# A change to a kernel

A Trainium2 kernel in raw Bass. Each change is traced through the code before it is run; then its result is given, and at the end why.

## The inputs

The reference program's inputs, by name, type and shape:

~~~text
x: float32 [64, 64, 1024]
cond_128: float32 [64, 128]
fside_S_0: float32 [64]
L0_cond_W0: float32 [128, 128]
L0_cond_b0: float32 [128]
L0_cond_W1: float32 [128, 128]
L0_cond_b1: float32 [128]
L0_cond_W2: float32 [128, 8]
L0_cond_b2: float32 [8]
L0_cond_weight: float32 [8, 64, 64, 1]
L0_cond_bias_k: float32 [8, 64]
L0_ffn_weight: float32 [1024, 1024]
L0_ffn_bias: float32 [1024]
L1_cond_weight: float32 [64, 16, 9]
L1_cond_c_weight: float32 [64, 128]
L1_ffn_W_q: int32 [1024, 1024]
L1_ffn_scale: float16 [1024, 8]
L1_ffn_zero: float16 [1024, 8]
L1_ffn_bias: float16 [1024]
~~~

## The kernel

This version passes the check below. Parts that the changes do not touch are left out, as marked.

~~~python
import concourse.bass as bass
from concourse import mybir
from contextlib import ExitStack
def adaln_ffn_kernel(nc, x, cond, fside, cw0, cb0, cw1, cb1, cw2, cb2, cwk, cbk,
                     f0w, f0b, convw, ctxw, f1q, f1s, f1z, f1b, out):
    fp32, bf16, fp16 = mybir.dt.float32, mybir.dt.bfloat16, mybir.dt.float16
    i32, i16 = mybir.dt.int32, mybir.dt.int16
    ALU, ACT, AX = mybir.AluOpType, mybir.ActivationFunctionType, mybir.AxisListType
    B, C, L = x.shape
    P = 128
    T = B * C // P
    NB = P // C
    K = cwk.shape[0]
    D = cond.shape[1]
    CG, TAPS = convw.shape[1], convw.shape[2]
    G = C // CG
    R8 = P // CG
    S = L // R8
    PAD = TAPS // 2
    KT = L // P
    NG = f1s.shape[1]
    H = 512
    Q4 = H // 2
    BG = NB * G
    SW = S + 2
    FP8_MAX, FP8_STEP = 448.0, 2.0 ** 20
    FP8_LEAST = 1.5 * 2.0 ** -6 * FP8_STEP
    assert (T, KT, R8, S, BG, D, L) == (32, 8, 8, 128, 8, P, 2 * H)
    x_t = x.rearrange("(t b) c l -> t (b c) l", b=NB)
    out_t = out.rearrange("(t b) c l -> t (b c) l", b=NB)
    ctx = ExitStack()
    with ctx:
        def sb(name, shape, dt):
            return ctx.enter_context(nc.sbuf_tensor(name, shape, dt))
        def sem(name):
            return ctx.enter_context(nc.semaphore(name))
        split_d = nc.dram_tensor("split_rows", (2, P, R8 * SW * 2), fp16, kind="Internal").ap()
        Y = sb("Y", [P, T * L], fp32)
        f0T = sb("f0T", [P, KT, L], bf16)
        f1T = sb("f1T", [P, KT, L], fp16)
        work = sb("work", [P, 9232], fp32)
        fixed = sb("fixed", [P, L], fp32)
        small = sb("small", [P, L], fp16)
        taps16 = sb("taps16", [P, 2, 2, G, R8, CG], fp16)
        consts = sb("consts", [P, 176], fp32)
        ident = sb("ident", [P, P], fp32)
        stat = sb("stat", [P, 48], fp32)
        def slot(n, k=1):
            return Y[:, n * L:(n + k) * L]
        def slot_dyn(t):
            return Y[:, bass.ds(t * L, L)]
        def mix_src(h, par, b):
            rows = pair[h][par * C:(par + 1) * C, :]
            return rows.rearrange("p (m c t b) -> p b t c m", m=2, c=KC // 2, t=T)[:, b]
        def mix_dst(h, par, b):
            rows = mixw[b * C:(b + 1) * C, :, b * C:(b + 1) * C]
            return rows.rearrange("p t (h c m o) -> p h o t c m", h=2, c=KC // 2, m=2)[:, h, par]
        def held(eng, value):
            return value if isinstance(value, int) else eng.snap(value)
        def w0c(r):
            return fixed[:, (r % 2) * H:(r % 2 + 1) * H].bitcast(bf16)
        def w1i(n):
            return (slot(16 + n) if n < 5 else work[:, (n * L):(n + 1) * L]).bitcast(i32)
        def last_raw(h):
            return work[:, (5 + h) * L + H:(6 + h) * L]
        def w1c(n):
            at = (8 * L, 7 * L, W0_SLOT, W0_SLOT, W0_SLOT + 1, 8 * L, 5 * L, 6 * L)[n]
            words = slot(at)[:, n % 2 * H:(n % 2 + 1) * H] if 2 <= n < 5 else work[:, at:at + H]
            return words.bitcast(fp16)
        mixw = work[:, 0:T * P].rearrange("p (t m) -> p t m", t=T)
        KC = P // K
        KF = C * C // KC
        KR = K * KC
        wkf = work[0:KR, 5 * L:5 * L + KF]
        attM = work[0:KR, 6 * L:6 * L + KC * B].rearrange("p (c b) -> p c b", c=KC)
        idle_rows = f1T[:, 0, 0:H]
        wide_taps = f0T[:, 0, 0:CG * R8 * 4].bitcast(fp32).rearrange("p (c j) -> p c j", c=CG)
        tapsf = slot(21)
        taps_rows = slot(22).rearrange("p (w c r) -> p w c r", w=R8, c=CG)
        mlp = slot(23)
        W0_SLOT = 24
        w0f = slot(W0_SLOT, 8).rearrange("p (r l) -> p r l", r=R8)
        wz = [work[:, 4096 + n * H:4096 + (n + 1) * H].bitcast(bf16) for n in range(2)]
        mw0, mw1 = mlp[:, 0:128], mlp[:, 128:256]
        emb, ctw = mlp[0:B, 256:384], mlp[:, 384:512]
        embT, ctwT = mlp[:, 512:576], mlp[:, 576:704]
        h0T, h1T = mlp[:, 704:768], mlp[:, 768:832]
        mw2 = mlp[:, 832:840]
        attR = mlp[0:B, 840:840 + KR]
        own_c = mlp[0:KR, 996:996 + KC]
        rowb = mlp[0:1, 976:984]
        mb0, mb1 = (f0T[0:1, R8 - 2, n * 2 * P:(n + 1) * 2 * P].bitcast(fp32) for n in range(2))
        ex = mlp[0:B, 986:994]
        fcol = mlp[:, 994:995]
        convraw = work[:, 9088:9088 + CG * TAPS].rearrange("p (c k) -> p c k", c=CG)
        mbk2 = f0T[0:KR, R8 - 1, 0:2 * P].bitcast(fp32)
        zs = small[:, 7 * P:8 * P]
        zero_of = lambda n: zs[:, n:KT * NG:KT]
        scale_of = lambda n: zs[:, KT * NG + n:2 * KT * NG:KT]
        zst = f0T[0:KT, 4:6, :].bitcast(fp16)
        expo = [work[:, n * H:(n + 1) * H].bitcast(bf16) for n in range(2)]
        qn = [work[:, L + n * H:L + (n + 1) * H].bitcast(bf16) for n in range(2)]
        qT = [work[:, 2 * L + n * H:2 * L + (n + 1) * H].bitcast(bf16).rearrange("p (k m) -> p k m", k=KT)
              for n in range(2)]
        wsum = work[:, 3 * L:4 * L]
        o = 4 * L
        split = work[:, o:o + R8 * SW].bitcast(fp16).rearrange("p (r s e) -> p r s e", r=R8, e=2)
        o += R8 * SW
        skewed = work[:, o - R8 * SW:o + 2].bitcast(fp16).rearrange("p (u q) -> p u q", u=2)[:, :, 0:R8 * SW]\
            .rearrange("p u (r s e) -> p u r s e", r=R8 // 2, e=2)
        convin = work[:, o:o + BG * SW].bitcast(fp16).rearrange("p (g s e) -> p g s e", g=BG, e=2)
        o += BG * SW
        y1s = [work[:, o + n * L:o + (n + 1) * L].bitcast(fp16).rearrange("p (e k m) -> p e k m", e=2, k=KT)
               for n in range(2)]
        NS = 3 * TAPS
        NC = NS + 2
        shifted = work[0:NC, o:o + L]
        b1_row = work[0:1, o + L:o + L + H].bitcast(fp16)
        b1_wide = fixed[0:1, :]
        assert o + 2 * L <= 8704
        ctxcol = consts[:, 0:T]
        window = consts[:, 32:32 + 2 * R8]
        windowp = consts[:, 48:72].bitcast(fp16).rearrange("p (u e) -> p e u", e=3)
        windowc = consts[:, 48:72].bitcast(fp16)
        tapcols = consts[:, 84:84 + 2 * NC]
        tapsum, tapsum2 = tapcols[:, 0:NS:3], tapcols[:, 1:NS:3]
        combT = work[0:NC, 8704:8704 + 2 * P]
        aggcol = consts[:, 144:144 + T]
        beside = [[(0, 1), (1, 1)], [(2, 1)]]
        cycle_groups = [[(3, 2), (5, 2)], [(7, 2), (9, 2)], [(11, 2), (13, 2)], [(15, 2), (17, 2)], [(19, 2), (21, 2)],
                        [(23, 2), (25, 1)], [(26, 2), (28, 1)], [(29, 2), (31, 0), (31, 1)]]
        groups = [g for c in beside + cycle_groups for g in c]
        NGRP = len(groups)
        amax_t = stat[:, 0:NGRP]
        part_max, w_part = stat[:, 40:41], stat[:, 33:34]
        w_rows = stat[:, 20:20 + R8]
        x_inv, w_inv = stat[:, 36:37], stat[:, 37:38]
        x_mul, w_mul = stat[:, 38:39], stat[:, 39:40]
        acc_neg = stat[:, 42:43]
        x_wide = consts[:, 80:81]
        nmax, rsum, rinv = stat[0:B, 43:44], stat[0:B, 44:45], stat[0:B, 45:46]
        gelu_probe = stat[:, 41:42]
        w_all, x_all = stat[0:1, 46:47], stat[0:1, 47:48]
        ones = work[0:1, 8960:8960 + P]
        ident_b = small[:, 0:P].bitcast(bf16)
        ident_h = small[:, P:2 * P]
        pair = [ctx.enter_context(nc.psum_tensor(f"pair{n}", [P, 2 * H], fp32)) for n in range(4)]
        ps = [pair[n // 2][:, (n % 2) * H:(n % 2 + 1) * H] for n in range(8)]
        def turned_taps(q):
            return tapsf[:, q * H:(q + 1) * H].rearrange("p (r f a) -> p f r a", r=R8 // 2, a=CG)
        def taps_part(e, q):
            return taps16[:, e, :, :, 4 * q:4 * q + 4].rearrange("p h g r a -> p (h g) r a")
        ld = {n: sem("ld_" + n) for n in ("emb", "mw0", "mw1", "mw2", "ctw", "mbk", "wk", "fcol", "zs", "b0", "b1",
                                          "convw", "window")}
        ld_w0 = [sem(f"ld_w0_{n}") for n in range(R8)]
        ld_f1 = [sem(f"ld_f1_{n}") for n in range(KT)]
        ld_x = [sem(f"ld_x{n}") for n in range(T)]
        ones_made = sem("ones_made")
        ident_zero = sem("ident_zero")
        mixw_zero = sem("mixw_zero")
        taps_zero = sem("taps_zero")
        window_zero = sem("window_zero")
        windowp_ones = sem("windowp_ones")
        agg_done = sem("agg_done")
        qT_in = [sem(f"qT_in{n}") for n in range(2)]
        ident_made = sem("ident_made")
        ident_cast = sem("ident_cast")
        mlp_mm = sem("mlp_mm")
        mlp_ev = sem("mlp_ev")
        own_made = sem("own_made")
        idle_zero = sem("idle_zero")
        mbk_zero = sem("mbk_zero")
        taps_made = sem("taps_made")
        taps_mm = sem("taps_mm")
        taps_ev = sem("taps_ev")
        taps_split = sem("taps_split")
        mix_mm = sem("mix_mm")
        placed_act = sem("placed_act")
        placed_dve = sem("placed_dve")
        zs_mm = sem("zs_mm")
        zs_ev = sem("zs_ev")
        w1_less = sem("w1_less")
        first_v = sem("first_v")
        first_wide = sem("first_wide")
        first_bits = sem("first_bits")
        first_sum = sem("first_sum")
        first_q = sem("first_q")
        q_turned = sem("q_turned")
        w_red = sem("w_red")
        w_chain = sem("w_chain")
        w_pe = sem("w_pe")
        w_step = sem("w_step")
        w0v = sem("w0v")
        w0v_first = sem("w0v_first")
        w0q = sem("w0q")
        w1d = sem("w1d")
        wT_mm = sem("wT_mm")
        wT_ev = sem("wT_ev")
        mixed = sem("mixed")
        mixed_ev = sem("mixed_ev")
        mixed_red = sem("mixed_red")
        x_pe = sem("x_pe")
        x_step = sem("x_step")
        ctx_done = sem("ctx_done")
        tapsum_red = sem("tapsum_red")
        tapcols_made = sem("tapcols_made")
        tapsum_made = sem("tapsum_made")
        tapsum_mm = sem("tapsum_mm")
        window_parts = sem("window_parts")
        wsum_mm = sem("wsum_mm")
        fixed_ev = sem("fixed_ev")
        shifted_mm = sem("shifted_mm")
        shifted_ev = sem("shifted_ev")
        fixed_mm = sem("fixed_mm")
        b1_cast = sem("b1_cast")
        ld_x2 = [sem(f"ld_x2_{n}") for n in range(2)]
        pads = sem("pads")
        wide_done = sem("wide_done")
        v_done = sem("v_done")
        q_step = sem("q_step")
        q_done = sem("q_done")
        f0_done = sem("f0_done")
        x1_done = sem("x1_done")
        hi_done = sem("hi_done")
        lo_done = sem("lo_done")
        moved_sp = [sem(f"moved_sp{b}") for b in range(NB)]
        moved_pool = [sem(f"moved_pool{b}") for b in range(NB)]
        split_out = sem("split_out")
        split_in = sem("split_in")
        conv_done = sem("conv_done")
        yhi_done = sem("yhi_done")
        ylo_done = sem("ylo_done")
        seeded = sem("seeded")
        f1_done = sem("f1_done")
        res_done = sem("res_done")
        stored = sem("stored")
        turns0 = {3 * r + 9 if r < R8 - 1 else T - 1: r for r in range(R8)}
        turns1 = {3 * n + 10: n for n in range(KT - 2)}
        turn_order = []
        for t in range(T):
            if t in turns0:
                turn_order.append(("w0", turns0[t]))
            if t in turns1:
                turn_order.append(("w1", turns1[t]))
        turn_order += [("w1", KT - 2), ("w1", KT - 1)]
        def turn_at(kind, n):
            return turn_order.index((kind, n))
        def split_row(g):
            return split[g * CG:(g + 1) * CG].rearrange("p r s e -> p (r s e)")
        def conv_row(g):
            return convin[:, g].rearrange("p s e -> p (s e)")
        block = ctx.enter_context(nc.Block())
        @block.sync
        def _(sp):
            row = lambda a: a.rearrange("(a n) -> a n", a=1)
            f0_rows = f0w.rearrange("(r s) l -> s r l", r=R8)
            def load_mixing(t):
                sp.dma_start(slot(t), x_t[t]).then_inc(ld_x[t], 16)
            def load_w0(r):
                sp.dma_start(w0f[:, r, :], f0_rows[:, r, :]).then_inc(ld_w0[r], 16)
            def load_w1(n):
                sp.dma_start(w1i(n), f1q[n * P:(n + 1) * P, :]).then_inc(ld_f1[n], 16)
            sp.dma_start(emb, cond).then_inc(ld["emb"], 16)
            sp.dma_start(mw0, cw0).then_inc(ld["mw0"], 16)
            sp.dma_start(mb0, row(cb0)).then_inc(ld["mw0"], 16)
            for r in range(3):
                load_w0(r)
            load_w0(3)
            load_mixing(0)
            sp.wait_ge(mbk_zero, 1)
            for b in range(NB):
                sp.dma_start(mbk2[0:KR:KC, b * C:(b + 1) * C], cbk).then_inc(ld["mbk"], 16)
            load_w0(4)
            load_w0(5)
            load_mixing(1)
            load_w0(6)
            load_w0(7)
            for z, src in enumerate((f1z, f1s)):
                sp.dma_start(zst[:, z, :], src.rearrange("(n p) g -> n (p g)", p=P)).then_inc(ld["zs"], 16)
            for n in range(7):
                for t in range(2 * n + 1, 2 * n + 3):
                    if t > 1:
                        load_mixing(t)
                if n == 5:
                    sp.wait_ge(mix_mm, 2)
                    sp.wait_ge(mlp_mm, 6)
                load_w1(n)
                if n in (1, 2):
                    r = slice((n - 1) * C, n * C)
                    sp.dma_start(ctw[r, :], ctxw).then_inc(ld["ctw"], 16)
                    sp.dma_start(fcol[r, :], fside.rearrange("(p a) -> p a", a=1)).then_inc(ld["fcol"], 16)
            load_mixing(15)
            sp.wait_ge(taps_split, 4)
            load_mixing(21)
            load_mixing(22)
            for t in range(16, 21):
                sp.wait_ge(w1_less, t - 15)
                load_mixing(t)
            sp.wait_ge(wT_mm, turn_at("w1", 1) + 1)
            load_w1(7)
            sp.wait_ge(ctx_done, 2)
            sp.wait_ge(agg_done, 2)
            load_mixing(23)
            for r in range(R8 - 1):
                sp.wait_ge(w0q, r + 1)
                if r < 2:
                    sp.wait_ge(wT_mm, turn_at("w1", 3 + r) + 1)
                load_mixing(W0_SLOT + r)
            for h in range(2):
                sp.wait_ge(w1_less, 6 + h)
                sp.dma_start(last_raw(h), x_t[T - 1, :, h * H:(h + 1) * H]).then_inc(ld_x[T - 1], 16)
            def load_x(t, n):
                sp.dma_start(slot_dyn(t), x_t[t]).then_inc(ld_x2[n], 16)
            def store(t):
                sp.wait_ge(res_done, 2 * t + 2)
                sp.wait_ge(x_step, 4)
                sp.dma_start(out_t[t], slot_dyn(t)).then_inc(stored, 16)
            def turn_q(t, n):
                sp.wait_ge(q_done, t - 2)
                sp.wait_ge(x_step, 4)
                load_x(t, n)
                sp.dma_start_transpose(out=qT[n], in_=qn[n]).then_inc(qT_in[n], 16)
            def turn(t, n, conv_read):
                both, back = held(sp, 2 * t + 2), held(sp, 16 * t - 16)
                if conv_read is not None:
                    conv_read = held(sp, conv_read)
                sp.wait_ge(lo_done, both)
                sp.dma_start(split_d[n], split.rearrange("p r s e -> p (r s e)")).then_inc(split_out, 16)
                sp.wait_ge(split_out, back)
                if conv_read is not None:
                    sp.wait_ge(conv_done, conv_read)
                sp.dma_start(convin.rearrange("p g s e -> p g (s e)"),
                             split_d[n].rearrange("(g c) (r f) -> (c r) g f", g=BG, r=R8)).then_inc(split_in, 16)
# ... lines 334 to 336 left out
            def move(t):
                sp.wait_ge(lo_done, 2 * t + 2)
                for b in range(NB):
                    if t:
                        sp.wait_ge(conv_done, b + 1)
                    for g in (b * G, b * G + 1):
                        sp.dma_start(conv_row(g), split_row(g)).then_inc(moved_sp[b], 16)
# ... lines 344 to 352 left out
            def phase2(t, n, more):
                store(t - 3)
                turn(t, n, 2 * t)
                if more:
                    turn_q(t + 2, n)
# ... lines 358 to 403 left out
            def times_w1(n):
                pool.wait_ge(zs_ev, 1)
                pool.wait_ge(w1_less, n + 1)
                nc.gpsimd.tensor_tensor(grp(w1c(n)), grp(w1c(n)), wide(scale_of(n)), ALU.mult).then_inc(w1d, 1)
            def round_w0(r):
                if r >= 2:
                    pool.wait_ge(wT_mm, turn_at("w0", r - 2) + 1)
                pool.wait_ge(w_chain, 3 * r + 3)
                nc.gpsimd.tensor_tensor(w0c(r), w0f[:, r, :], wz[r % 2], ALU.subtract).then_inc(w0q, 1)
# ... lines 413 to 484 left out
            def keep_mixed(t):
                for h in range(2 if t == T - 1 else 1):
                    c = slice(h * H, (h + 1) * H) if t == T - 1 else slice(0, L)
                    act.wait_ge(mixed, t + 1 + h)
                    if t == T - 1:
                        act.wait_ge(w0q, R8)
                    nc.scalar.activation(slot(t)[:, c], pair[t % 2][:, c], ACT.Identity, bias=aggcol[:, t:t + 1])\
                        .then_inc(mixed_ev, 1)
            def keep_turned(dst, dt, at):
                act.wait_ge(wT_mm, at + 1)
                pb = ps[4 + at % 2][:, :].bitcast(dt).rearrange("p (k q) -> p k q", k=KT)
                nc.scalar.copy(dst, pb).then_inc(wT_ev, 1)
            def keep_w0(r):
                keep_turned(f0T[:, :, r * P:(r + 1) * P], bf16, turn_at("w0", r))
            def keep_w1(n):
                keep_turned(f1T[:, :, n * P:(n + 1) * P], fp16, turn_at("w1", n))
            def scale_w0(r):
                if r >= 2:
                    act.wait_ge(w0q, r - 1)
                nc.scalar.activation(wz[r % 2], w0f[:, r, :], ACT.Copy, scale=w_mul).then_inc(w0v, 1)
            def scaled(t, n=None):
                if n is None:
                    act.wait_ge(first_q, 6)
                else:
                    act.wait_ge(q_done, t - 3)
                nc.scalar.activation(expo[1 if n is None else n], slot_dyn(t), ACT.Copy, scale=x_wide).then_inc(wide_done, 1)
                nc.scalar.activation(slot_dyn(t), slot_dyn(t), ACT.Copy, scale=x_mul).then_inc(v_done, 1)
            def first_scaled(t):
                for h in range(2):
                    c = slice(h * H, (h + 1) * H)
                    act.wait_ge(x_step, 2)
                    if t == 0:
                        act.wait_ge(first_wide, h + 1)
                    nc.scalar.activation(slot(t)[:, c], slot(t)[:, c], ACT.Copy, scale=x_mul).then_inc(first_v, 1)
            def keep_first_q(t, h):
                pb = ps[(6 if t == 2 else 4) + h][:, 0:H // 2].bitcast(bf16).rearrange("p (k m) -> p k m", k=KT // 2)
                act.wait_ge(q_turned, 2 * t + h + 1)
                if t == 2:
                    act.wait_ge(f0_done, 2)
                nc.scalar.copy(qT[t % 2][:, 4 * h:4 * h + 4, :], pb).then_inc(qT_in[t % 2], 8)
# ... lines 525 to 537 left out
            def first_hi(h):
                act.wait_ge(x1_done, h + 1)
                s = slice(h * S // 2, (h + 1) * S // 2)
                v = slot(0).rearrange("p (s u r) -> p u r s", u=2, r=R8 // 2)
                nc.scalar.copy(skewed[:, :, :, s, 0], v[:, :, :, s]).then_inc(hi_done, 1)
            def yhi(t, n):
                for b in range(NB):
                    act.wait_ge(conv_done, 2 * t + b + 1)
                    nc.scalar.copy(y1s[n][:, 0, :, b * C:(b + 1) * C].rearrange("p r (g a) -> p g r a", g=G),
                                   ps[4 + b][:, :].rearrange("p (g r a) -> p g r a", g=G, r=R8)).then_inc(yhi_done, 1)
            def keep_sums(h):
                act.wait_ge(shifted_mm, h + 1)
                nc.scalar.copy(shifted[0:NS, h * H:(h + 1) * H], ps[h][0:NS, :]).then_inc(shifted_ev, 1)
            def keep_fixed(h):
                c = slice(h * H, (h + 1) * H)
                act.wait_ge(fixed_mm, h + 1)
                nc.scalar.copy(fixed[:, c], ps[2 + h][:, :]).then_inc(fixed_ev, 1)
                act.wait_ge(wsum_mm, h + 1)
                nc.scalar.copy(wsum[:, c], ps[6 + h][:, :]).then_inc(fixed_ev, 1)
# ... lines 557 to 608 left out
            def loop_step(t, n):
                scaled(t + 2, n)
                hi(t)
                yhi(t - 1, 1 - n)
# ... lines 613 to 622 left out
        def round_offset(dve, src, z, mul, step, n0):
            nc.vector.tensor_scalar(z.bitcast(i16), z.bitcast(i16), 0x7F80, 0x0040,
                                    ALU.bitwise_and, ALU.bitwise_or).then_inc(step, 1)
            dve.wait_ge(step, n0 + 1)
            nc.vector.tensor_scalar(z, z, 1.5 * 2.0 ** -6, FP8_STEP, ALU.max, ALU.mult).then_inc(step, 1)
            dve.wait_ge(step, n0 + 2)
            nc.vector.scalar_tensor_tensor(out=src, in0=src, scalar=mul, in1=z, op0=ALU.mult, op1=ALU.add)\
                .then_inc(step, 1)
        @block.vector
        def _(dve):
            def clear_mixw(n):
                nc.vector.memset(mixw[:, n * R8:(n + 1) * R8, :], 0.0).then_inc(mixw_zero, 1)
# ... lines 635 to 642 left out
            def largest_w0(r):
                dve.wait_ge(ld_w0[r], 16)
                nc.vector.tensor_reduce(w_rows[:, r:r + 1], w0f[:, r, :], AX.X, ALU.max,
                                        apply_absolute_value=True).then_inc(w_red, 1)
# ... lines 647 to 660 left out
            def scales(inv, mul, src, step):
                nc.vector.tensor_scalar(inv, src, 1e-12, 1.0 / FP8_MAX, ALU.max, ALU.mult).then_inc(step, 1)
                dve.wait_ge(step, 1)
                nc.vector.reciprocal(mul, inv).then_inc(step, 1)
                dve.wait_ge(step, 2)
            def place_last():
                dve.wait_ge(mixw_zero, 4)
                dve.wait_ge(mix_mm, 2)
                for b in range(NB):
                    ev = nc.vector.tensor_copy(mix_dst(1, 1, b), mix_src(1, 1, b))
                ev.then_inc(placed_dve, 1)
            def largest_mixed(n):
                t, k = groups[n]
                if t < T - 1:
                    dve.wait_ge(mixed_ev, t + k)
                    part = slot(t, k)
                else:
                    dve.wait_ge(mixed_ev, T + k)
                    part = slot(t)[:, k * H:(k + 1) * H]
                nc.vector.tensor_reduce(stat[:, n:n + 1], part, AX.X, ALU.max,
                                        apply_absolute_value=True).then_inc(mixed_red, 1)
            def less_w1(n):
                dve.wait_ge(zs_ev, 1)
                dve.wait_ge(ld_f1[n], 16)
                if 2 <= n < 5:
                    dve.wait_ge(w0q, n // 4 + 1)
                if n == 5:
                    dve.wait_ge(wT_mm, turn_at("w1", 0) + 1)
                if n >= 6:
                    dve.wait_ge(w1_less, n)
                grp = lambda a: a.rearrange("p (g k) -> p g k", g=NG)
                zero = zero_of(n).unsqueeze(2).to_broadcast([P, NG, L // NG])
                nc.vector.tensor_tensor(grp(w1c(n)), grp(w1i(n)), zero, ALU.subtract).then_inc(w1_less, 1)
# ... lines 694 to 714 left out
            for r in range(R8):
# ... lines 716 to 718 left out
                less_w1(r)
                for g in cycle_groups[r]:
                    largest_mixed(groups.index(g))
            dve.wait_ge(mixed_red, NGRP)
# ... lines 723 to 757 left out
            def offset(t, n):
                dve.wait_ge(wide_done, t - 2)
                z = expo[n].bitcast(i16)
                nc.vector.tensor_scalar(z, z, 0x7F80, 0x0040, ALU.bitwise_and, ALU.bitwise_or).then_inc(q_step, 1)
                dve.wait_ge(q_step, 2 * t - 5)
                dve.wait_ge(v_done, t - 2)
                nc.vector.scalar_tensor_tensor(out=slot_dyn(t), in0=expo[n], scalar=FP8_LEAST, in1=slot_dyn(t),
                                               op0=ALU.max, op1=ALU.add).then_inc(q_step, 1)
            def quantise(t, n, ge):
                dve.wait_ge(qT_in[n], ge)
                dve.wait_ge(q_step, 2 * t - 4)
                nc.vector.scalar_tensor_tensor(out=qn[n], in0=expo[n], scalar=FP8_LEAST, in1=slot_dyn(t), op0=ALU.max,
                                               op1=ALU.subtract).then_inc(q_done, 1)
            def residual0(t, n, ge, hs=(0, 1)):
                dve.wait_ge(ld_x2[n], ge)
                for h in hs:
                    dve.wait_ge(f0_done, 2 * t + h + 1)
                    v = Y[:, bass.ds(t * L + h * H, H)]
                    nc.vector.scalar_tensor_tensor(out=v, in0=ps[h][:, :], scalar=acc_neg, in1=v, op0=ALU.mult,
                                                   op1=ALU.add).then_inc(x1_done, 1)
            def first_lo(h):
                dve.wait_ge(hi_done, h + 1)
                s = slice(h * S // 2, (h + 1) * S // 2)
                v = slot(0).rearrange("p (s u r) -> p u r s", u=2, r=R8 // 2)
                nc.vector.tensor_tensor(skewed[:, :, :, s, 1], v[:, :, :, s], skewed[:, :, :, s, 0], ALU.subtract)\
                    .then_inc(lo_done, 1)
            def lo(t):
                v = slot_dyn(t).rearrange("p (s r) -> p r s", r=R8)
                for h in range(2):
                    dve.wait_ge(hi_done, 2 * t + h + 1)
                    r = slice(4 * h, 4 * h + 4)
                    s = slice(h, h + S)
                    nc.vector.tensor_tensor(split[:, r, s, 1], v[:, r, :], split[:, r, s, 0], ALU.subtract)\
                        .then_inc(lo_done, 1)
            def ylo(t, n):
                for b in range(NB):
                    dve.wait_ge(yhi_done, 2 * t + b + 1)
                    part = lambda e: y1s[n][:, e, :, b * C:(b + 1) * C].rearrange("p r (g a) -> p g r a", g=G)
                    nc.vector.tensor_tensor(part(1), ps[4 + b][:, :].rearrange("p (g r a) -> p g r a", g=G, r=R8),
                                            part(0), ALU.subtract).then_inc(ylo_done, 1)
            def residual1(t, h):
                dve.wait_ge(f1_done, 2 * t + h + 1)
                v = Y[:, bass.ds(t * L + h * H, H)]
                nc.vector.tensor_tensor(v, ps[2 + h][:, :], v, ALU.add).then_inc(res_done, 1)
            def seed(t, h, first=False):
                if not first:
                    dve.wait_ge(res_done, 2 * t - 1 + h)
                c = slice(h * H, (h + 1) * H)
                nc.vector.scalar_tensor_tensor(out=ps[2 + h][:, :], in0=wsum[:, c], scalar=ctxcol[:, bass.ds(t, 1)],
                                               in1=fixed[:, c], op0=ALU.mult, op1=ALU.add).then_inc(seeded, 1)
# ... lines 808 to 835 left out
            def step(t, n, ge, more=True):
                residual1(t - 3, 1)
                if more:
                    offset(t + 1, 1 - n)
                    quantise(t + 1, 1 - n, ge if n else ge - 16)
                seed(t - 2, 1)
                residual0(t, n, ge)
                lo(t)
                residual1(t - 2, 0)
                ylo(t - 1, 1 - n)
                seed(t - 1, 0)
# ... lines 847 to 870 left out
        def _(pe):
            mm = nc.tensor.matmul
            def keep_clock(n, cols=P):
                for _ in range(n):
                    mm(ps[7][:, 0:cols], idle_rows[:, 0:P], idle_rows[:, 0:cols], start=True, stop=True)
# ... lines 876 to 879 left out
            nc.tensor.transpose(ps[0][:, 0:B], emb, ident[0:B, 0:B]).then_inc(mlp_mm, 1)
            pe.wait_ge(ld["mw0"], 32)
            pe.wait_ge(ones_made, 1)
            mm(ps[1][:, 0:B], mb0, ones[0:1, 0:B], start=True, stop=False)
            keep_clock(2)
            pe.wait_ge(mlp_ev, 1)
            mm(ps[1][:, 0:B], mw0, embT, start=False, stop=True).then_inc(mlp_mm, 1)
            pe.wait_ge(ld["mw1"], 32)
            mm(ps[2][:, 0:B], mb1, ones[0:1, 0:B], start=True, stop=False)
            pe.wait_ge(mlp_ev, 2)
            mm(ps[2][:, 0:B], mw1, h0T, start=False, stop=True).then_inc(mlp_mm, 1)
            pe.wait_ge(ld["mw2"], 32)
            mm(ps[3][0:B, 0:K], ones[0:1, 0:B], rowb, start=True, stop=False)
            pe.wait_ge(mlp_ev, 3)
            mm(ps[3][0:B, 0:K], h1T, mw2, start=False, stop=True).then_inc(mlp_mm, 1)
            keep_clock(16)
            pe.wait_ge(mlp_ev, 7)
            nc.tensor.transpose(ps[6][0:KR, 256:256 + B], attR, ident[0:B, 0:B]).then_inc(mlp_mm, 1)
            def turned_tap_rows(ws):
                pe.wait_ge(taps_made, 3)
                for w in ws:
                    last = nc.tensor.transpose(pair[2][:, w * P:(w + 1) * P],
                                               taps_rows[:, w].rearrange("p c r -> p (c r)"), ident[:, :])
                if w == R8 - 1:
                    last.then_inc(taps_mm, 1)
            keep_clock(8)
            pe.wait_ge(ld["wk"], 16)
            for h in range(2):
                pe.wait_ge(mlp_ev, 8 + h)
                for m in range(2):
                    last = mm(ps[2 * h + m][:, :], wkf[:, m * 2 * C:(m + 1) * 2 * C],
                              attM[:, h * KC // 2:(h + 1) * KC // 2].rearrange("p c b -> p (c b)"),
                              start=True, stop=True)
                last.then_inc(mix_mm, 1)
            turned_tap_rows(range(R8))
            pe.wait_ge(ld["mbk"], 32)
            mm(ps[6][:, 320:384], mbk2, attM[:, 0, :], start=True, stop=True).then_inc(mlp_mm, 1)
            def mixed_tile(t):
                pe.wait_ge(ld_x[t], 32 if t == T - 1 else 16)
                if t >= 2:
                    pe.wait_ge(mixed_ev, t - 1)
                for h in range(2):
                    raw = last_raw(h) if t == T - 1 else slot(t)[:, h * H:(h + 1) * H]
                    last = mm(ps[2 * (t % 2) + h][:, :], mixw[:, t, :], raw, start=True, stop=True)
                    if h or t == T - 1:
                        last.then_inc(mixed, 1)
                    if t == 4 and h == 0:
                        pe.wait_ge(w_red, R8 + 2)
                        mm(ps[7][:, 128:129], ones, w_all, start=True, stop=True).then_inc(w_pe, 1)
            def turned(at, dt, src, idt):
                if at >= 2:
                    pe.wait_ge(wT_ev, at - 1)
                else:
                    pe.wait_ge(taps_ev, 1)
                pb = ps[4 + at % 2][:, :].bitcast(dt)
                for k in range(KT):
                    last = nc.tensor.transpose(pb[:, k * P:(k + 1) * P], src(k), idt)
                last.then_inc(wT_mm, 1)
            def turned0(r):
                pe.wait_ge(ident_cast, 3)
                pe.wait_ge(w0q, r + 1)
                turned(turn_at("w0", r), bf16, lambda k: w0c(r)[:, k * P:(k + 1) * P], ident_b)
            def turned1(n):
                pe.wait_ge(w1d, n + 1)
                turned(turn_at("w1", n), fp16, lambda k: w1c(n)[:, bass.ds(R8 - 1 - k, S, R8)], ident_h)
            pe.wait_ge(placed_act, 2)
            pe.wait_ge(placed_dve, 1)
            for t in range(T):
                mixed_tile(t)
                if t == 3:
                    pe.wait_ge(w_red, R8 + 1)
                    nc.tensor.transpose(ps[7][0:1, 0:P], w_part, ident[:, :]).then_inc(w_pe, 1)
                if t == 4:
                    pe.wait_ge(ident_cast, 3)
                    pe.wait_ge(agg_done, 2)
                    pe.wait_ge(ld["zs"], 32)
                    for z in range(2):
                        for g in range(NG):
                            o8 = (z * NG + g) * KT
                            last = nc.tensor.transpose(ps[6][:, 384:384 + P // 2].bitcast(fp16)[:, o8:o8 + KT],
                                                       zst[:, z, g::NG], ident_h[0:KT, 0:KT])
                    last.then_inc(zs_mm, 1)
                if t == 11:
                    pe.wait_ge(ld["ctw"], 32)
                    nc.tensor.transpose(ps[6][:, P:2 * P], ctw, ident[:, :]).then_inc(mlp_mm, 1)
                if t == 13:
                    pe.wait_ge(mlp_ev, 10)
                    mm(ps[6][:, 0:B], ctwT, embT, start=True, stop=True).then_inc(mlp_mm, 1)
                if t == 17:
                    pe.wait_ge(w_step, 2)
                    pe.wait_ge(tapsum_red, 2)
                    for k in range(2):
                        last = nc.tensor.transpose(ps[7][0:NC, H - (2 - k) * P:H - (1 - k) * P],
                                                   tapcols[:, k * NC:(k + 1) * NC], ident[:, :])
                    last.then_inc(tapsum_mm, 1)
                if t in turns0:
                    turned0(turns0[t])
                if t in turns1:
                    turned1(turns1[t])
            def turned_first_q(t, h):
                pb = ps[(6 if t == 2 else 4) + h][:, 0:H // 2].bitcast(bf16)
                pe.wait_ge(first_q, 2 * t + h + 1)
                if t == 1:
                    pe.wait_ge(qT_in[0], 8 * h + 8)
                if t == 2:
                    pe.wait_ge(fixed_ev, 2 * h + 2)
                for k in range(4):
                    at = (4 * h + k) * P
                    last = nc.tensor.transpose(pb[:, k * P:(k + 1) * P], qn[t % 2][:, at:at + P], ident_b)
                last.then_inc(q_turned, 1)
            def keep_clock_wide(n):
                for _ in range(n):
                    mm(ps[5][:, :], ident_b, f0T[:, 0, 0:H], start=True, stop=True)
            def first_ffn0_by_columns():
                for h in range(2):
                    pe.wait_ge(shifted_ev, h + 1)
                    for k in range(KT):
                        if h == 0 and k % 4 == 0:
                            pe.wait_ge(qT_in[0], 2 * k + 8)
                        last = mm(ps[h][:, :], qT[0][:, k, :], f0T[:, k, h * H:(h + 1) * H],
                                  start=(k == 0), stop=(k == KT - 1))
                    last.then_inc(f0_done, 1)
            def first_ffn0(t, n, before):
                for kh in range(2):
                    pe.wait_ge(qT_in[n], before + 8 * kh + 8)
                    for h in range(2):
                        if kh == 0:
                            if t:
                                pe.wait_ge(x1_done, 2 * t - 1 + h)
                            else:
                                pe.wait_ge(shifted_ev, h + 1)
                        for k in range(4 * kh, 4 * kh + 4):
                            last = mm(ps[h][:, :], qT[n][:, k, :], f0T[:, k, h * H:(h + 1) * H],
                                      start=(k == 0), stop=(k == KT - 1))
                        if kh:
                            last.then_inc(f0_done, 1)
            def ffn0(t, n, ge):
                pe.wait_ge(qT_in[n], ge)
                for h in range(2):
                    pe.wait_ge(x1_done, 2 * t - 1 + h)
                    for k in range(KT):
                        last = mm(ps[h][:, :], qT[n][:, k, :], f0T[:, k, h * H:(h + 1) * H],
                                  start=(k == 0), stop=(k == KT - 1))
                    last.then_inc(f0_done, 1)
            def conv(t, first=False):
                if not (isinstance(t, int) and t < 2):
                    pe.wait_ge(split_in, 16 * t - 16)
                for b in range(NB):
                    if isinstance(t, int) and t < 2:
                        pe.wait_ge(moved_sp[b], 32 * t + 32)
                        pe.wait_ge(moved_pool[b], 32 * t + 32)
                    if not first:
                        pe.wait_ge(ylo_done, 2 * t - 1 + b)
                    for g in range(G):
                        parts = [(xp, wp, h) for xp, wp in ((0, 0), (0, 1), (1, 0)) for h in range(2)]
                        for j, (xp, wp, h) in enumerate(parts):
                            last = mm(ps[4 + b][:, g * P:(g + 1) * P], convin[:, b * G + g, h:h + S, xp],
                                      taps16[:, wp, h, g].rearrange("p r a -> p (r a)"),
                                      start=(j == 0), stop=(j == len(parts) - 1))
                    last.then_inc(conv_done, 1)
            def ffn1(t, n, h):
                pe.wait_ge(ylo_done, 2 * t + 2)
                pe.wait_ge(seeded, 2 * t + 1 + h)
                for e in range(2):
                    for k in range(KT):
                        last = mm(ps[2 + h][:, :], y1s[n][:, e, k, :], f1T[:, k, h * H:(h + 1) * H],
                                  start=False, stop=(e == 1 and k == KT - 1), skip_group_check=True)
                last.then_inc(f1_done, 1)
            def weight_sums(h, ks):
                c = slice(h * H, (h + 1) * H)
                for k in ks:
                    last = mm(ps[h][0:NS, :], windowc[:, 3 * (R8 - 1 - k):3 * (R8 - 1 - k) + NS], f1T[:, k, c],
                              start=(k == 0), stop=(k == KT - 1))
                if ks[-1] == KT - 1:
                    last.then_inc(shifted_mm, 1)
            def fixed_part(h):
                pe.wait_ge(shifted_ev, h + 1)
                mm(ps[2 + h][:, :], combT[:, 0:P], shifted[:, h * H:(h + 1) * H], start=True, stop=True)\
                    .then_inc(fixed_mm, 1)
            def wsum_part(h):
                mm(ps[6 + h][:, :], combT[:, P:2 * P], shifted[:, h * H:(h + 1) * H], start=True, stop=True)\
                    .then_inc(wsum_mm, 1)
            for n in (KT - 2, KT - 1):
                turned1(n)
            pe.wait_ge(wT_ev, 2 * KT - 2)
            pe.wait_ge(window_parts, 2)
            pe.wait_ge(windowp_ones, 1)
            pe.wait_ge(mixed_ev, T - 1)
            weight_sums(0, range(0, 5))
            pe.wait_ge(mixed_red, NGRP + 1)
            nc.tensor.transpose(ps[7][0:1, 0:P], part_max, ident[:, :]).then_inc(x_pe, 1)
            weight_sums(0, range(5, KT))
            pe.wait_ge(mixed_red, NGRP + 2)
            mm(ps[7][:, 128:129], ones, x_all, start=True, stop=True).then_inc(x_pe, 1)
            pe.wait_ge(wT_ev, 2 * KT)
            weight_sums(1, range(KT))
            pe.wait_ge(tapsum_made, 1)
            pe.wait_ge(ld["b0"], 32)
            pe.wait_ge(mixed_ev, T + 1)
            fixed_part(0)
            turned_first_q(0, 0)
            wsum_part(0)
            turned_first_q(0, 1)
            first_ffn0_by_columns()
            turned_first_q(1, 0)
            turned_first_q(1, 1)
            fixed_part(1)
            first_ffn0(1, 1, 0)
            pe.wait_ge(x_step, 4)
            wsum_part(1)
            turned_first_q(2, 0)
            keep_clock_wide(4)
            turned_first_q(2, 1)
            keep_clock_wide(6)
            pe.wait_ge(taps_split, 4)
            conv(0, True)
            first_ffn0(2, 0, 16)
            def step(t, n, ge, first=False):
                if not first:
                    ffn0(t, n, ge)
                ffn1(t - 2, n, 0)
                conv(t - 1)
                ffn1(t - 2, n, 1)
            step(2, 0, 32, True)
            step(3, 1, 32)
            with pe.Fori(4, T - 1, 2) as i:
                step(i, 0, 8 * i + 16)
                step(i + 1, 1, 8 * i + 16)
            ffn1(T - 2, 0, 0)
            conv(T - 1)
            ffn1(T - 2, 0, 1)
            ffn1(T - 1, 1, 0)
            for n in range(2):
                pe.wait_ge(seeded, 2 * T + n)
                for e in range(2):
                    for k in range(KT):
                        last = mm(ps[3 * (1 - n)][:, 0:Q4], y1s[1][:, e, k, :],
                                  f1T[:, k, H + n * Q4:H + (n + 1) * Q4],
                                  start=False, stop=(e == 1 and k == KT - 1), skip_group_check=True)
                last.then_inc(f1_done, 1)
_INS = ['x', 'cond_128', 'fside_S_0', 'L0_cond_W0', 'L0_cond_b0', 'L0_cond_W1', 'L0_cond_b1', 'L0_cond_W2',
        'L0_cond_b2', 'L0_cond_weight', 'L0_cond_bias_k', 'L0_ffn_weight', 'L0_ffn_bias', 'L1_cond_weight',
        'L1_cond_c_weight', 'L1_ffn_W_q', 'L1_ffn_scale', 'L1_ffn_zero', 'L1_ffn_bias']
def kernel(**inputs):
    import numpy as _np
    import concourse.bacc as _bacc
    from concourse import mybir as _mybir
    from concourse.bass_utils import run_bass_kernel_spmd as _run
    nc = _bacc.Bacc("TRN2", target_bir_lowering=False, num_devices=1)
    arrays, args = {}, []
    for name in _INS:
        a = _np.ascontiguousarray(inputs[name])
        arrays[f"in_{name}_dram"] = a
        args.append(nc.dram_tensor(f"in_{name}_dram", a.shape, _mybir.dt.from_np(a.dtype), kind="ExternalInput").ap())
    out = nc.dram_tensor("out_dram", inputs['x'].shape, _mybir.dt.float32, kind="ExternalOutput").ap()
    adaln_ffn_kernel(nc, *args, out)
    return _run(nc, [arrays], core_ids=[0]).results[0]["out_dram"]
~~~

## The check

Each version is built for the chip and then run in the instruction-level simulator with its race detector on. The run must end, and the outputs must be finite and agree with the reference within bounds. A version can fail by a data race, a semaphore race, a deadlock, NaN or inf, wrong values, a read of memory that it has not written, or a refusal by the build. The simulator fills memory that was never written with NaN and refuses most reads of bytes that still belong to an earlier tile.

## Change 1, to the kernel above

~~~diff
--- before.py
+++ after.py
@@ -127,8 +127,8 @@
         combT = work[0:NC, 8704:8704 + 2 * P]
         aggcol = consts[:, 144:144 + T]
         beside = [[(0, 1), (1, 1)], [(2, 1)]]
-        cycle_groups = [[(3, 2), (5, 2)], [(7, 2), (9, 2)], [(11, 2), (13, 2)], [(15, 2), (17, 2)], [(19, 2), (21, 2)],
-                        [(23, 2), (25, 1)], [(26, 2), (28, 1)], [(29, 2), (31, 0), (31, 1)]]
+        cycle_groups = [[(3, 2), (5, 2)], [(7, 2), (9, 1)], [(10, 2), (12, 1)], [(13, 2), (15, 2)], [(17, 2), (19, 1)],
+                        [(20, 2), (22, 2)], [(24, 2), (26, 2)], [(28, 2), (30, 1), (31, 0), (31, 1)]]
         groups = [g for c in beside + cycle_groups for g in c]
         NGRP = len(groups)
         amax_t = stat[:, 0:NGRP]
@@ -1077,9 +1077,11 @@
             pe.wait_ge(ld["b0"], 32)
             pe.wait_ge(mixed_ev, T + 1)
             fixed_part(0)
+            keep_clock_wide(2)
             turned_first_q(0, 0)
             wsum_part(0)
             turned_first_q(0, 1)
+            keep_clock_wide(1)
             first_ffn0_by_columns()
             turned_first_q(1, 0)
             turned_first_q(1, 1)
~~~

### Trace

1. Hunks in order.
- `cycle_groups` is redrawn. It feeds `groups`, `NGRP`, `amax_t = stat[:, 0:NGRP]`, the `mixed_red` thresholds and the `mixed_ev` waits of `largest_mixed`.
- `keep_clock_wide(2)` goes between `fixed_part(0)` and `turned_first_q(0, 0)` on the PE queue. It writes all of `ps[5]` and reads `ident_b` and `f0T[:, 0, 0:H]`.
- `keep_clock_wide(1)` goes between `turned_first_q(0, 1)` and `first_ffn0_by_columns()`, with the same target and operands.

2. Coverage of the groups. Beside: 0, 1, 2. Cycles: 3-4, 5-6 | 7-8, 9 | 10-11, 12 | 13-14, 15-16 | 17-18, 19 | 20-21, 22-23 | 24-25, 26-27 | 28-29, 30, 31 left half, 31 right half. Every tile appears once, and both halves of 31 appear. The count is 3 + 2·2 + 3·0 over cycle 0, and so on: 3+2+2+2+2+2+2+2+4 = 21. The old total was 3+7·2+3 = 20.

3. Does column 20 now collide? `amax_t` becomes `stat[:, 0:21]`, while `w_rows = stat[:, 20:20 + R8]` starts at column 20. Group index 20 is `(31, 1)`, written in cycle r=7. `w_rows` is filled by `largest_w0`, and its use ends in the `w_red` chain: PE waits `w_red, R8 + 1` to transpose `w_part`, then `w_red, R8 + 2` for the ones matmul, and `w_mul` follows. `round_w0` needs `w_chain`, and `less_w1(2)` on DVE waits for `w0q` 1, downstream of `w_mul`. By cycle 7 column 20 has therefore been consumed, as far as the printed lines show. The lines that form `w_part` are left out. The overlap is a reuse of a dead column; `dve.wait_ge(mixed_red, NGRP)` now asks for 21 and covers the final write.

4. Can the new grouping stall DVE? Highest `mixed_ev` needed per cycle, old then new: r=0 7/7, r=1 11/10, r=2 15/13, r=3 19/17, r=4 23/20, r=5 26/24, r=6 29/28, r=7 33/33. No cycle asks for more than before, so `less_w1` is never held behind a later tile. PE's `NGRP + 1` and `NGRP + 2` shift along with the symbol.

5. Is a slot overwritten before its now later reduction? Examples are tile 11 in cycle 2 (before, cycle 2) and tile 9 in cycle 1. Mixed slots are next rewritten by `first_scaled`, which waits `x_step, 2`, after all reductions. `less_w1(2..4)` writes slots 24 and 25, but mixing loads of those wait for `wT_mm` of w1 turns 3 and 4. Nothing opens here.

6. First filler, `keep_clock_wide(2)`. Who last used `ps[5]`? There are 16 weight turns, `ps[4 + at % 2]`, and at=15 lands in `ps[5]`. ACT evacuates it with `wT_ev` reaching 16. PE executes `pe.wait_ge(wT_ev, 2 * KT)`, which is 16, before `weight_sums(1, ...)`, thus before the filler. The same wait covers the reads of `f0T`, written by `keep_w0`; `ident_b` was covered by `ident_cast`. Operands are bf16 by bf16 with 512 fp32 columns, one bank. The following transposes in `turned_first_q(0, 1)` come later on the same PE queue, and the Trainium skill's TensorE page says matmuls start and complete in program order. This filler is sound.

7. Second filler, `keep_clock_wide(1)`. For t=0, h=1, `pb = ps[(6 if t == 2 else 4) + h]` is `ps[5]`, columns 0:256 in fp32 words. Four transposes put quantised tile 0, k = 4..7, there, and the last increments `q_turned` to 2. ACT's `keep_first_q(0, 1)` picks the same bank, waits `q_turned, 2 * t + h + 1` = 2, and copies it into `qT[0][:, 4:8, :]`, then increments `qT_in[0]` by 8 to 16.

8. Is there any PE wait between the last transpose and the filler matmul? `keep_clock_wide` holds only `mm(ps[5][:, :], ident_b, f0T[:, 0, 0:H], start=True, stop=True)`, with no wait. The wait on `qT_in[0]` at 16 sits in `first_ffn0_by_columns` (k = 4: `2 * k + 8` = 16), after the filler. The call before it is `turned_first_q(0, 1)`, whose only wait is `first_q, 2`. So PE overwrites all 512 words of `ps[5]` as soon as the transposes issue, while ACT is released by that same transpose completion.

9. Compare the older fillers. They follow `turned_first_q(2, 0)` and `(2, 1)`, which use `ps[6]` and `ps[7]`; before them, `turned_first_q(1, 1)` also fills `ps[5]`, but `first_ffn0(1, 1, 0)` waits `qT_in[1]` at 16, closing its evacuation. The new place has no such wait.

10. Consequence: a PE write and an ACT read of one bank, unordered, on partitions 0-127. The Trainium skill's PSUM page calls this a bank collision even for different addresses; here the bytes overlap too. If the write wins, `qT[0]` holds weight rows for k = 4..7, which would give wrong values, but the race comes first.

11. Weighing: the regrouping holds, the first filler holds, and the second filler has an unordered write against `keep_first_q(0, 1)` on every schedule. The forecast is a data race on `ps[5]`, with wrong values ranked behind it.

Verdict before the run: it fails with a data race (chance of passing: 3 in 100).

### Result

The version failed with a data race.

~~~text
PsumBankConflict: PSUM bank conflict (core 0): Activation READ(pair2) and the earlier PE WRITE(pair2) both use PSUM bank 5, partitions 0-31, and nothing orders them: the earlier instruction is PE instruction #297 and engine Activation is only synchronized with PE instructions through #296.
Prior Instruction I-1833 :  PE Matmult out=[dt.float32@pair2_set+512:[[1024, 128], [1, 512]]] in=[dt.bfloat16@f0T_set:[[8192, 128], [1, 512]], dt.bfloat16@small_set:[[1024, 128], [1, 128]]] start_tensor_calc=True stop_tensor_calc=True tile_size=(128, 128) tile_position=(0, 0) 
Current Instruction I-610 : ACT TensorCopy out=[dt.bfloat16@work_set+4608:[[18464, 128], [1, 512]]] in=[dt.bfloat16@pair2_set+1024:[[2048, 128], [1, 512]]]  update:S[qT_in0]+=8
~~~

## Trying a fix

Steps 7 and 8 found it: PE #297 is the filler matmul on bank 5, and Activation, in keep_first_q(0, 1), is synchronized only through #296, the last transpose. Issuing the filler before turned_first_q(0, 1) puts it under that q_turned increment and needs no new wait.

~~~diff
--- before.py
+++ after.py
@@ -1081,6 +1081,6 @@
             turned_first_q(0, 0)
             wsum_part(0)
+            keep_clock_wide(1)
             turned_first_q(0, 1)
-            keep_clock_wide(1)
             first_ffn0_by_columns()
             turned_first_q(1, 0)
~~~

The moved filler overwrites ps[5] after wT_ev reached 16 and before the transposes fill it, so the q_turned wait covers it and qT[0] receives the transposed data. No count changes. What remains is the regrouping: column 20 of stat is shared with w_rows, whose last reader is in left-out lines, though likely finished by then. That is a small risk, and a pass is expected. Chance of passing: 92 in 100.

The patched version passed the check.

The pass confirms the order: the filler now precedes the transposes that raise `q_turned`, so the wait in `keep_first_q(0, 1)` covers it. This cures the fault with no added wait. It gives up the filler's place between the last transpose and `first_ffn0_by_columns()`. The forecast's view of `stat` column 20 guessed at left-out lines; the pass did not test the regrouping alone, and the patched version was not run on a chip.

## Why change 1 failed

A semaphore wait covers the PE work up to the matmul or transpose that raises it, not a later matmul. The older fillers were safe because `first_ffn0(1, 1, 0)` had already waited for `qT_in[1]` at 16. The Trainium skill's PSUM page says that the chip does not arbitrate a TensorE write against a ScalarE read in one bank and quadrant: it raises an error, and the read can return wrong data.

The trace in hindsight. Steps 7 and 8 decided it.

Step 2 is false in "3 + 2·2 + 3·0 over cycle 0": the groups are 3 + 7·2 + 4 = 21.

Step 5 is false in "Examples are tile 11 in cycle 2 (before, cycle 2)" as a case of a later reduction. Tiles 11 and 9 keep their cycles; tile 10 moves from cycle 1 to cycle 2. It is also too broad in "Mixed slots are next rewritten by `first_scaled`": the later tiles are rewritten by `scaled`, which waits for `first_q` at 6 or for `q_done`.

Step 10 is false in "`qT[0]` holds weight rows for k = 4..7": the copy would view fp32 words made from `f0T[:, 0, 0:256]` as bf16 pairs.

Step 3's reuse of `stat` column 20 partly rested on left-out lines. The patched version keeps it and the first filler and passes, so the check found no fault in either there.

To carry over. When adding a clock-keeping matmul to a PE queue, find the last evacuation of its target bank and the PE wait that covers it at that exact place; the same helper being safe later proves nothing.
